# A change to a kernel

A Trainium2 kernel in raw Bass. Each change is traced through the code before it is run; then its result is given, and at the end why.

## The inputs

From the reference program:

~~~python
kernel_name = 'mk_xattn_seq_d2_seqx_r4_8f3493'
~~~

The reference program's inputs, by name, type and shape:

~~~text
x: float32 [2, 1024, 256]
ctx_768: float32 [2, 77, 192]
mask_BxS_bf0: bool [2, 1024]
mask_BxS2_bf0: bool [2, 77]
L0_xattn_ln1_g: float32 [256]
L0_xattn_ln1_b: float32 [256]
L0_xattn_ln2_g: float32 [256]
L0_xattn_ln2_b: float32 [256]
L0_xattn_ln3_g: float32 [256]
L0_xattn_ln3_b: float32 [256]
L0_xattn_sa_wq: float32 [256, 1024]
L0_xattn_sa_wk: float32 [256, 1024]
L0_xattn_sa_wv: float32 [256, 1024]
L0_xattn_sa_wo: float32 [1024, 256]
L0_xattn_sa_bo: float32 [256]
L0_xattn_ca_wq: float32 [256, 1024]
L0_xattn_ca_wk: float32 [192, 1024]
L0_xattn_ca_wv: float32 [192, 1024]
L0_xattn_ca_wo: float32 [1024, 256]
L0_xattn_ca_bo: float32 [256]
L0_xattn_ff_w1: float32 [256, 2048]
L0_xattn_ff_b1: float32 [2048]
L0_xattn_ff_w2: float32 [1024, 256]
L0_xattn_ff_b2: float32 [256]
L1_xattn_ln1_w: float32 [256]
L1_xattn_ln1_b: float32 [256]
L1_xattn_qkv_w: float32 [256, 768]
L1_xattn_qkv_b: float32 [768]
L1_xattn_proj_w: float32 [256, 256]
L1_xattn_proj_b: float32 [256]
L1_xattn_ln2_w: float32 [256]
L1_xattn_ln2_b: float32 [256]
L1_xattn_q_w: float32 [256, 256]
L1_xattn_q_b: float32 [256]
L1_xattn_k_w: float32 [192, 256]
L1_xattn_k_b: float32 [256]
L1_xattn_v_w: float32 [192, 256]
L1_xattn_v_b: float32 [256]
L1_xattn_out_w: float32 [256, 256]
L1_xattn_out_b: float32 [256]
L1_xattn_ln3_w: float32 [256]
L1_xattn_ln3_b: float32 [256]
L1_xattn_mlp1_w: float32 [256, 1024]
L1_xattn_mlp1_b: float32 [1024]
L1_xattn_mlp2_w: float32 [1024, 256]
L1_xattn_mlp2_b: float32 [256]
~~~

## The kernel

This version passes the check below. Parts that the changes do not touch are left out, as marked.

~~~python
from contextlib import ExitStack
import concourse.bass as bass
from concourse import mybir
F32 = mybir.dt.float32
F32R = mybir.dt.float32r
BF16 = mybir.dt.bfloat16
U8 = mybir.dt.uint8
ALU = mybir.AluOpType
ACT = mybir.ActivationFunctionType
AX = mybir.AxisListType
P = 128
B, T, D = 2, 1024, 256
# ... lines 13 to 15 left out
KD = D // P
KC, CW = 2, DC // 2
HEADS = 16
EPS = 1e-5
LOW = -1e30
HALF = 512
DMA = 16
QT = T // P
def fetch_early(sp, prefetch):
    for dst, src, sem in prefetch:
        sp.dma_start(dst, src).then_inc(sem, DMA)
def lin(g, b, per, k):
    return g * (2 * per) + (b * per + k)
class Step:
    def __init__(self, sem, n=0):
        self.sem, self.n = sem, n
# ... lines 32 to 36 left out
def attention(nc, name, cfg, hT, ident, ones, w, oT, spare=None, prefetch=()):
    G, dh, causal, biased = cfg["G"], cfg["dh"], cfg["causal"], cfg["biased"]
    wide = dh == 64
    NG = HEADS // G
    GD = G * dh
    KT = T // P
    NQ = 2 if wide else 1
    MROW = 64 if wide else 96
    QS = G if wide else G // 2
    VW = P // G
    SCALE = float(dh) ** -0.5
    NE = G * KT
    NP = 2 * G
    NADD = G * (KT - 2) if wide else 0
# ... lines 51 to 69 left out
    for kt in range(KT):
# ... lines 71 to 83 left out
        out, at, passed = [], 0, 0
# ... lines 85 to 116 left out
    def after(g, b):
        return (g, 1) if b == 0 else (g + 1, 0)
# ... lines 119 to 123 left out
        last = isinstance(g, int) and (g, b) == (NG - 1, 1)
        return lin(g, b, NCH, NF + (0 if last else NF) + c)
    def front_bank(g, b, i):
        return i % 2 if isinstance(g, int) and (g, b) == (0, 0) else (b * NCH + NF - NCH + i) % 2
    def den_bank(g, b, c):
        last = isinstance(g, int) and (g, b) == (NG - 1, 1)
        return (b * NCH + NF + (0 if last else NF) + c) % 2
    with ExitStack() as ctx:
        def sb(n, shape, dt=F32):
            return ctx.enter_context(nc.sbuf_tensor(f"{name}_{n}", shape, dt))
        def ps(n, shape):
            return ctx.enter_context(nc.psum_tensor(f"{name}_{n}", shape, F32))
        def sem(n):
            return ctx.enter_context(nc.semaphore(f"{name}_{n}"))
        q_stage = sb("q_stage", [P, 2, QS, NQ, T], F32R)
        k_stage = sb("k_stage", [P, 2, G, NQ, T], F32R)
        v_buf = sb("v_buf", [P, 2, KT, P])
        if wide:
            q_hi, q_lo = sb("q_hi", [P, T], F32R), sb("q_lo", [P, T], F32R)
            k_hi, k_lo = sb("k_hi", [P, T], F32R), sb("k_lo", [P, T], F32R)
        else:
            k_sum = sb("k_sum", [P, 2, HALF])
        p_buf = sb("p_buf", [P, NP, T])
        if spare is None:
            acc, recip = None, sb("recip", [P, T])
# ... lines 149 to 152 left out
            wq, wk = sb("wq", [P, KD, P]), sb("wk", [P, KD, P])
        else:
            wq, wk = [sb(n, [P, KD, HEADS // 2, 4, 32]) for n in ("wq", "wk")]
# ... lines 156 to 158 left out
        wv = sb("wv", [P, KD, GD])
        bv = sb("bv", [P, GD]) if biased else None
        mx = sb("mx", [P, 2, G, QT, 2])
        m_row = sb("m_row", [P, G, QT])
        m_hi = sb("m_hi", [P, G, QT], F32R)
        m_parts = sb("m_parts", [P, G, 2, QT])
        m_turned = sb("m_turned", [2 * G * QT, P], F32R)
        junk = sb("junk", [P, 2, HALF], BF16 if causal else F32) if biased else None
        front_ps = [ps(f"front{i}", [P, HALF]) for i in range(2)]
        score_ps = [ps(f"score{i}", [P, T]) for i in range(2)]
        out_ps = ps("out", [P, T])
        cleared = sem("cleared") if wide else None
        w_in = sem("w_in")
        front_full = sem("front_full")
        hi_done = sem("hi_done")
        drained = sem("drained")
        stage_in = sem("stage_in") if wide else None
        all_in = None if wide else sem("all_in")
        set_up = None if wide else sem("set_up")
        max_in = sem("max_in")
        m_step = sem("m_step")
        score_full = sem("score_full")
        exp_done = sem("exp_done")
        diag_done = sem("diag_done") if causal else None
        added = sem("added") if NADD else None
        pv_done = sem("pv_done")
# ... lines 185 to 187 left out
        def cols(ap, g, width, start=0):
            return ap[:, :, bass.ds(g * width + start, width)]
# ... lines 190 to 209 left out
        NS = len(stage_dmas(0)) if wide else 0
        NALL = 3 * 6 + 1
        ROWS = 2 * G // QS
        with nc.Block() as block:
# ... lines 214 to 231 left out
                def both(g, b):
                    g2, b2 = after(g, b)
                    last = isinstance(g2, int) and g2 == NG - 1
                    front(g2, b2, g2 + 1 if b2 == 1 and not last else None)
# ... lines 236 to 343 left out
                def front(g, b):
                    for _, it, i in FRONT:
                        front_item(g, b, it, i)
                def both(g, b):
                    for which, it, i in WOVEN:
                        if which == "back":
                            back_piece(g, b, it)
                        else:
                            front_item(*after(g, b), it, i)
                    denominators(g, b)
# ... lines 354 to 413 left out
                def front(g, b):
                    for _, it, i in FRONT:
                        front_item(g, b, it, i)
                def both(g, b):
                    for which, it, i in WOVEN:
                        if which == "back":
                            back_piece(g, b, it)
                        else:
                            front_item(*after(g, b), it, i)
# ... lines 423 to 427 left out
            def _(dve):
# ... lines 429 to 446 left out
                def front_item(g, b, item, i):
# ... lines 448 to 451 left out
                    if kind in ("q", "k"):
# ... lines 453 to 456 left out
                        if wide:
                            hi, lo = (k_hi, k_lo) if kind == "k" else (q_hi, q_lo)
                            dve.tensor_tensor(lo[:, at], fr[:], hi[:, at].bitcast(F32), ALU.subtract).then_inc(drained, 1)
                        elif kind == "q":
                            r = g * (G // 2) + item[2]
                            lo = q_stage[32:64, b, item[2], 0, at]
                            dve.scalar_tensor_tensor(out=lo, in0=fr[32:64, :], scalar=bq[32:64, r:r + 1],
                                                     in1=lo.bitcast(F32), op0=ALU.add, op1=ALU.subtract).then_inc(drained, 1)
                        else:
                            for h in range(2):
                                lo = k_stage[64:96, b, 2 * item[2] + h, 0, at]
# ... lines 468 to 471 left out
                    elif kind == "v":
                        dve.wait_ge(front_full, c + 1)
                        n = HALF // GD
                        src = fr[:, 0:n * GD].rearrange("p (t j d) -> p t j d", t=n, j=G)
                        dst = v_buf[:, b, item[1] * n:item[1] * n + n, :].rearrange("p t (j d) -> p t j d", j=G)
# ... lines 477 to 482 left out
                    elif kind == "m":
                        _, j, qt, half, width = item
# ... lines 485 to 507 left out
                def finish(g, b):
                    dst = oT[:, bass.ds(g, 1), b * T:(b + 1) * T] if not isinstance(g, int) else oT[:, g:g + 1, b * T:(b + 1) * T]
# ... lines 510 to 518 left out
                    else:
                        dve.wait_ge(pv_done, lin(g, b, KT, KT))
                        dve.reciprocal(recip[:], out_ps[:]).then_inc(norm, 1)
                        dve.wait_ge(norm, lin(g, b, 2, 1))
                        dve.stream_shuffle(recip[:], recip[:], [dh] * 32).then_inc(norm, 1)
                        dve.wait_ge(norm, lin(g, b, 2, 2))
                        dve.tensor_tensor(dst[:, 0], out_ps[:], recip[:], ALU.mult).then_inc(out_done, 1)
                def front(g, b):
                    for _, it, i in FRONT:
                        front_item(g, b, it, i)
                def both(g, b):
                    for which, it, i in WOVEN:
                        if which == "front":
                            front_item(*after(g, b), it, i)
                    finish(g, b)
                walk(dve, front, both, finish)
            @block.gpsimd
            def _(pool):
                if wide:
                    pool.memset(q_stage[:].bitcast(F32)[64:P, :, :, 1, :], 0.0).then_inc(cleared, 1)
                if causal:
                    def both(g, b):
                        for kt in range(KT):
                            for j in range(G):
                                i = kt * G + j
                                blk = p_buf[:, (b * NE + i) % NP, kt * P:(kt + 1) * P]
                                pool.wait_ge(exp_done, lin(g, b, NE, i + 1))
                                nc.gpsimd.affine_select(out=blk, in_=blk, compare_op=ALU.is_ge, fill=0.0, base=0,
                                                        pattern=[[1, P]], channel_multiplier=-1).then_inc(diag_done, 1)
                    walk(pool, lambda g, b: None, both, both)
                elif NADD:
                    def both(g, b):
                        for kt in range(1, KT - 1):
                            for j in range(G):
                                i = kt * G + j
                                cur = p_buf[:, (b * NE + i) % NP, :]
                                pool.wait_ge(exp_done, lin(g, b, NE, i + 1))
                                if kt == 1:
                                    first = isinstance(g, int) and (g, b) == (0, 0)
                                    if j == 0 and not first:
                                        pg, pb = (g, 0) if b == 1 else (g - 1, 1)
                                        pool.wait_ge(front_full, lin(pg, pb, NCH, 2 * NF + 2))
                                    prev = p_buf[:, (b * NE + i - G) % NP, :]
                                else:
                                    pool.wait_ge(added, lin(g, b, NADD, (kt - 2) * G + j + 1))
# ... lines 564 to 569 stand in the diff
    HR = P // dh
    QG = HEADS // HR
    PAIRS, CH = HEADS // 2, NT // HALF
    VW = 64 if wide else 32
    ROUNDS, SR = (PAIRS, CH) if wide else (CH, PAIRS)
    PQ = 1 if wide else HR // 2
    TQ = HALF // P
    U = 2 * TQ
    SCALE = float(dh) ** -0.5
    LAST = ROUNDS * SR
    def at(n):
        g, s = n
        return g + s // SR, s % SR
    def exists(n):
        g, s = at(n)
        return not isinstance(g, int) or 0 <= g < ROUNDS
    def chunk(n):
        g, s = at(n)
        return s if wide else g
    def pair(n):
        g, s = at(n)
        return g if wide else s
    def wait(eng, sem, n, k, per=1):
        g, s = n
        if isinstance(g, int):
            v = ((g * SR + s) + k) // per if per > 1 else g * SR + s + k
            if v > 0:
                eng.wait_ge(sem, v)
        else:
            assert per == 1
            eng.wait_ge(sem, g * SR + (s + k))
# ... lines 601 to 617 left out
    with ExitStack() as ctx:
        def sb(n, shape, dt=F32):
            return ctx.enter_context(nc.sbuf_tensor(f"{name}_{n}", shape, dt))
        def sem(n):
            return ctx.enter_context(nc.semaphore(f"{name}_{n}"))
        keys = sb("keys", [P, QG, HR, B, TC])
        v_all = sb("v_all", [P, PAIRS, B, 2, VW])
        w_in = kv["sem"]
# ... lines 626 to 630 left out
        cleared = sem("cleared")
        v_set = sem("v_set")
        with ExitStack() as ctx2:
            def sb2(n, shape, dt=F32):
                return ctx2.enter_context(nc.sbuf_tensor(f"{name}_{n}", shape, dt))
            DA = HEADS * dh
            wk, wv, bk, bv = kv["wk"], kv["wv"], kv.get("bk"), kv.get("bv")
            k_sb = sb2("k_sb", [P, 2, B, TC])
            own = sb2("own", [P, HR])
            VC = min(DA, HALF)
            NV = B * DA // VC
            kps = [ctx2.enter_context(nc.psum_tensor(f"{name}_kps{i}", [P, B, TC], F32)) for i in range(2)]
            vps = [ctx2.enter_context(nc.psum_tensor(f"{name}_vps{i}", [P, VC], F32)) for i in range(4)]
            with nc.Block() as block:
                NWD = 4 if biased else 2
                @block.gpsimd
                def _(pool):
                    pool.memset(own[:], 1.0).then_inc(made, 1)
                    pool.memset(v_all[:], 0.0).then_inc(cleared, 1)
                    pool.wait_ge(made, 1)
                    nc.gpsimd.affine_select(out=own[:], in_=own[:], compare_op=ALU.is_ge, fill=0.0, base=0,
                                            pattern=[[-dh, HR]], channel_multiplier=1).then_inc(made, 1)
                    pool.wait_ge(made, 2)
                    nc.gpsimd.affine_select(out=own[:], in_=own[:], compare_op=ALU.is_ge, fill=0.0, base=dh - 1,
                                            pattern=[[dh, HR]], channel_multiplier=-1).then_inc(made, 1)
                @block.tensor
                def _(pe):
                    pe.wait_ge(w_in, DMA * NWD)
                    for g in range(QG):
                        if g >= 2:
                            pe.wait_ge(k_out, g - 1)
                        for k in range(KC):
                            mm = pe.matmul(kps[g % 2][:], wk[0:CW, k, g * P:(g + 1) * P], ctxT[0:CW, :, k, 0:TC],
                                           start=(k == 0), stop=(k == KC - 1))
                        mm.then_inc(k_full, 1)
                    for i in range(NV):
                        b, c = i % B, i // B
                        for k in range(KC):
                            mm = pe.matmul(vps[i][0:TC, :], ctxT[0:CW, b, k, 0:TC], wv[0:CW, k, c * VC:(c + 1) * VC],
# ... lines 670 to 672 left out
                def _(act):
                    if biased:
                        act.wait_ge(w_in, DMA * NWD)
                    for g in range(QG):
                        act.wait_ge(k_full, g + 1)
                        if g >= 2:
                            act.wait_ge(k_set, B * (g - 1))
                        nc.scalar.activation(k_sb[:, g % 2], kps[g % 2][:], ACT.Identity,
                                             bias=bk[:, g:g + 1] if biased else 0.0).then_inc(k_out, 1)
                @block.vector
                def _(dve):
# ... lines 684 to 690 left out
                    NP_ = VC // dh // 2
# ... lines 692 to 701 left out
        wq = sb("wq", [P, KD, P if wide else D])
# ... lines 703 to 712 left out
        q_ps = ctx.enter_context(nc.psum_tensor(f"{name}_q_ps", [P, HALF], F32))
        s_ps = [ctx.enter_context(nc.psum_tensor(f"{name}_s_ps{i}", [P, 2, HALF], F32)) for i in range(2)]
        t_ps = ctx.enter_context(nc.psum_tensor(f"{name}_t_ps", [P, 2, HALF], F32))
        o_ps = ctx.enter_context(nc.psum_tensor(f"{name}_o_ps", [P, HALF], F32))
# ... lines 717 to 726 left out
        exp_done = sem("exp_done")
# ... lines 728 to 734 left out
        def scores(n):
            return s_ps[n[1] % 2][:, :, 0:TQ * TC].rearrange("p h (u k) -> p h u k", u=TQ)
# ... lines 737 to 745 left out
                def load_v(g):
                    sp.dma_start(v_cur[:], v_all[:, bass.ds(g, 1)].squeeze(1)).then_inc(v_in, DMA)
# ... lines 748 to 925 left out
        self.sem, self.base = sem, 0
# ... lines 927 to 932 left out
def project_norm(nc, shared, name, src, wts, loads, early, x, ln, hT, ident, out, prefetch=()):
    with ExitStack() as ctx:
        def sb(n, shape, dt=F32):
            return ctx.enter_context(nc.sbuf_tensor(f"{name}_{n}", shape, dt))
        KN = src.shape[1] if src is not None else 0
        wt, bias_b, lns = wts.get("w"), wts.get("bias"), wts["ln"]
# ... lines 939 to 944 left out
        prod = [ctx.enter_context(nc.psum_tensor(f"{name}_prod{i}", [P, GROUP, D], F32)) for i in range(2)]
        turned = [ctx.enter_context(nc.psum_tensor(f"{name}_turned{i}", [P, KD, HALF], F32)) for i in range(2)]
# ... lines 947 to 977 left out
            def _(pool):
                if KN:
                    pool.wait_ge(loaded.sem, loaded.since(DMA * len(loads)))
                    for i in range(NGRP):
                        at = slice(i * GROUP, (i + 1) * GROUP)
                        nc.gpsimd.tensor_tensor(x[:, at, :], x[:, at, :],
                                                bias_b[:].unsqueeze(1).to_broadcast((P, GROUP, D)),
                                                ALU.add).then_inc(x_ready.sem, 1)
# ... lines 986 to 1075 left out
def hidden_layer(nc, name, hT, w1, b1, gated, hid, prefetch=()):
# ... lines 1077 to 1079 left out
    with ExitStack() as ctx:
        def sem(n):
            return ctx.enter_context(nc.semaphore(f"{name}_{n}"))
        NB = 2 if gated else 1
        w = ctx.enter_context(nc.sbuf_tensor(f"{name}_w1", [P, 2, NB, KD, P], F32))
        w_hi, w_lo = [ctx.enter_context(nc.sbuf_tensor(f"{name}_w1_{n}", [P, 2, NB, KD, P], F32R)) for n in ("hi", "lo")]
        h_hi, h_lo = [ctx.enter_context(nc.sbuf_tensor(f"{name}_h_{n}", [P, KD, NT], F32R)) for n in ("hi", "lo")]
        bb = ctx.enter_context(nc.sbuf_tensor(f"{name}_b1", [P, 2, NB], F32))
        gate = ctx.enter_context(nc.sbuf_tensor(f"{name}_gate", [P, NC4, HALF], F32)) if gated else None
# ... lines 1089 to 1097 left out
        done = sem("done")
        last = done if gated else gelu
        def bank(u, c, n):
            return banks[4 * n + c] if gated else banks[4 * u + c]
        def walk(eng, tile):
            tile(0, 0, (0, 1))
            tile(0, 1, (1, 0))
            with eng.Fori(1, MT // 2 - 1, 1) as i:
                tile(i, 0, (i, 1))
                tile(i, 1, (i + 1, 0))
            tile(MT // 2 - 1, 0, (MT // 2 - 1, 1))
            tile(MT // 2 - 1, 1, None)
# ... lines 1110 to 1201 left out
def constants(nc, a, ident, ones, ctxT, key_mask, ctx_low, prefetch):
    with ExitStack() as ctx:
        def sb(n, shape, dt=F32):
            return ctx.enter_context(nc.sbuf_tensor(f"const_{n}", shape, dt))
        def sem(n):
            return ctx.enter_context(nc.semaphore(f"const_{n}"))
        c_in = sb("ctx", [P, B, DC])
        m_in = sb("mask", [P, B, QT], U8)
        r_in = sb("rmask", [P, B, TC], U8)
        ps = [ctx.enter_context(nc.psum_tensor(f"const_ps{i}", [P, HALF], F32)) for i in range(B)]
# ... lines 1212 to 1215 left out
        with nc.Block() as block:
            @block.sync
            def _(sp):
                with nc.allow_non_contiguous_dma("masks, once"):
                    sp.dma_start(c_in[0:TC], a["ctx_768"].rearrange("b t c -> t b c")).then_inc(loaded, DMA)
                    for b in range(B):
                        sp.dma_start(m_in[:, b, :], a["mask_BxS_bf0"][b].rearrange("(t p) -> p t", p=P)).then_inc(loaded, DMA)
                        sp.dma_start(r_in[:, b, :], a["mask_BxS2_bf0"][b:b + 1, :].to_broadcast((P, TC))).then_inc(loaded, DMA)
                    fetch_early(sp, prefetch)
                    sp.wait_ge(loaded, DMA * LOADS)
            @block.gpsimd
            def _(pool):
                pool.memset(ones[:], 1.0)
                pool.memset(ident[:], 0.0).then_inc(made, 1)
                pool.wait_ge(made, 1)
                nc.gpsimd.affine_select(out=ident[:], in_=ident[:], compare_op=ALU.not_equal, fill=1.0, base=0,
                                        pattern=[[-1, P]], channel_multiplier=1).then_inc(made, 1)
            @block.tensor
            def _(pe):
                pe.wait_ge(loaded, DMA * LOADS)
                pe.wait_ge(made, 2)
                for b in range(B):
                    for k in range(KC):
                        mm = pe.transpose(ps[b][0:CW, k * P:k * P + TC], c_in[0:TC, b, k * CW:(k + 1) * CW],
                                          ident[0:TC, 0:TC])
                    mm.then_inc(turned, 1)
            @block.vector
            def _(dve):
                dve.wait_ge(loaded, DMA * LOADS)
                dve.tensor_scalar(key_mask[:], m_in[:], -3e38, 3e38, ALU.mult, ALU.mult)
                dve.tensor_scalar(ctx_low[:], r_in[:], LOW, None, ALU.mult)
                for b in range(B):
                    dve.wait_ge(turned, b + 1)
                    for k in range(KC):
                        dve.tensor_copy(ctxT[0:CW, b, k, 0:TC], ps[b][0:CW, k * P:k * P + TC])
LOW_AT = [P * qt * (qt + 1) // 2 for qt in range(QT + 1)]
def causal_masks(nc, mask, low, spare_rows):
    with ExitStack() as ctx:
# ... lines 1254 to 1256 left out
        done = ctx.enter_context(nc.semaphore("low_done"))
        with nc.Block() as block:
            @block.sync
            def _(sp):
                for b in range(B):
                    sp.dma_start(rows[:, b, :], mask[b:b + 1, :].to_broadcast((P, T))).then_inc(loaded, DMA)
            @block.vector
            def _(dve):
                dve.memset(spare_rows, 0.0)
                dve.wait_ge(loaded, DMA * B)
                for b in range(B):
                    for qt in range(QT):
                        dve.tensor_scalar(low[:, b, LOW_AT[qt]:LOW_AT[qt + 1]], rows[:, b, 0:(qt + 1) * P], LOW, None,
                                          ALU.mult).then_inc(keys, 1)
            @block.gpsimd
            def _(pool):
                for b in range(B):
                    for qt in range(QT):
                        pool.wait_ge(keys, b * QT + qt + 1)
                        blk = low[:, b, LOW_AT[qt + 1] - P:LOW_AT[qt + 1]]
                        nc.gpsimd.affine_select(out=blk, in_=blk, compare_op=ALU.is_ge, fill=LOW, base=0,
                                                pattern=[[-1, P]], channel_multiplier=1).then_inc(done, 1)
                pool.wait_ge(done, B * QT)
def decoder_blocks(nc, a, out):
    L0 = {k[len("L0_xattn_"):]: v for k, v in a.items() if k.startswith("L0_")}
    L1 = {k[len("L1_xattn_"):]: v for k, v in a.items() if k.startswith("L1_")}
    def by_rows(ap, p=P):
        return ap.rearrange("(k p) n -> p k n", p=p)
# ... lines 1285 to 1289 left out
    out_dram = out.rearrange("b t d -> (b t) d").rearrange("(t p) d -> p t d", p=P)
    with ExitStack() as ctx:
        def keep(n, shape, dt=F32):
            return ctx.enter_context(nc.sbuf_tensor(n, shape, dt))
        def scoped(n, shape, dt=F32):
            return nc.sbuf_tensor(n, shape, dt)
        norm_sems = {n: Shared(ctx.enter_context(nc.semaphore(f"norm_{n}"))) for n in NORM_SEMS}
        norm_in = norm_sems["loaded"].sem
        kv_in = [ctx.enter_context(nc.semaphore(f"kv_in{i}")) for i in range(2)]
        ident, ones = keep("ident", [P, P]), keep("ones", [P, 64])
        ctxT = keep("ctxT", [P, B, KC, TC + 1])
        key_mask = keep("key_mask", [P, B, QT])
        ctx_low = keep("ctx_low", [P, B, TC])
        lns = keep("ln", [P, 2, KD])
        hT = keep("hT", [P, KD, NT])
        x = keep("x", [P, TT, D])
        def ln_loads(g, b):
            return [(lns[:, i, :], v.rearrange("(k p) -> p k", p=P), norm_in) for i, v in enumerate((g, b))]
        def norm_loads(wts, pieces, bias, ln):
            out = [(dst, src, norm_in) for dst, src in pieces]
            out.append((wts["bias"][:], row(bias).to_broadcast((P, D)), norm_in))
            return out + (ln_loads(*ln) if ln else [])
        first = [(x[:], x_dram, norm_in)] + ln_loads(L0["ln1_g"], L0["ln1_b"])
        constants(nc, a, ident, ones, ctxT, key_mask, ctx_low, first)
        project_norm(nc, norm_sems, "ln01", None, {"ln": lns}, first, True, x, True, hT, ident, None)
# ... lines 1315 to 1323 stand in the diff
                    kv = {"wk": wk, "wv": wv, "sem": kv_in[0]}
                    fetch_kv = [(wk[0:CW], by_rows(L0["ca_wk"], CW), kv_in[0]), (wv[0:CW], by_rows(L0["ca_wv"], CW), kv_in[0])]
                    loads = norm_loads(wts, [(w_out[:], by_rows(L0["sa_wo"]))], L0["sa_bo"], (L0["ln2_g"], L0["ln2_b"]))
                    project_norm(nc, norm_sems, "po0", oT, wts, loads + [(x[:], x_dram, norm_in)], False, x, True, hT, ident,
                                 None, fetch_kv)
                    loads = norm_loads(wts, [(w_out[:], by_rows(L0["ca_wo"]))], L0["ca_bo"], (L0["ln3_g"], L0["ln3_b"]))
                    cross_attention(nc, "ca0", wide, hT, ctxT, ident, kv, {"q": by_rows(L0["ca_wq"])}, oT, loads)
                project_norm(nc, norm_sems, "pc0", oT, wts, loads, True, x, True, hT, ident, None)
                loads = norm_loads(wts, [(w_out[:], by_rows(L0["ff_w2"]))], L0["ff_b2"], (L1["ln1_w"], L1["ln1_b"]))
                hidden_layer(nc, "ff0", hT, by_rows(L0["ff_w1"]), column(L0["ff_b1"]), True, oT, loads)
                project_norm(nc, norm_sems, "pf0", oT, wts, loads, True, x, True, hT, ident, None)
        thin = {"G": 4, "dh": 16, "biased": True}
        NG = HEADS // 4
        with scoped("w_out1", [P, NG, D]) as w_out, scoped("bias_out1", [P, D]) as bias_out, \
                scoped("o1", [P, NG, NT]) as oT:
            wts = {"w": w_out, "bias": bias_out, "ln": lns}
            def padded(ap):
                v = ap.rearrange("(g j d) n -> j d g n", g=NG, j=4)
                return [(w_out[32 * j:32 * j + 16, :, :], v[j]) for j in range(4)]
            loads = norm_loads(wts, padded(L1["proj_w"]), L1["proj_b"], (L1["ln2_w"], L1["ln2_b"]))
            with scoped("low", [P, B, LOW_AT[QT]], BF16) as low:
                causal_masks(nc, a["mask_BxS_bf0"], low, w_out[:])
                attention(nc, "sa1", {**thin, "causal": True}, hT, ident, ones,
                          {"q": by_rows(L1["qkv_w"]), "bq": column(L1["qkv_b"]),
                           "bv": row(L1["qkv_b"])[:, 2 * D:3 * D],
                           "head_rows": a["head_rows"], "key_bias": lambda b, kt: key_mask[:, b, kt:kt + 1],
                           "key_low": lambda b, qt, k0, n: low[:, b, LOW_AT[qt] + k0:LOW_AT[qt] + k0 + n]}, oT,
                          prefetch=loads)
            with scoped("wk1", [P, KC, D]) as wk, scoped("wv1", [P, KC, D]) as wv, \
                    scoped("bk1", [P, D // P]) as bk, scoped("bv1", [P, D]) as bv:
                kv = {"wk": wk, "wv": wv, "bk": bk, "bv": bv, "sem": kv_in[1]}
# ... lines 1355 to 1357 left out
                project_norm(nc, norm_sems, "po1", oT, wts, loads, True, x, True, hT, ident, None, fetch_kv)
# ... lines 1359 to 1362 left out
            project_norm(nc, norm_sems, "pc1", oT, wts, loads, True, x, True, hT, ident, None)
# ... lines 1364 to 1383 left out
    for name, value in inputs.items():
# ... lines 1385 to 1394 left out
~~~

## The check

Each version is built for the chip and then run in the instruction-level simulator with its race detector on. The run must end, and the outputs must be finite and agree with the reference within bounds. A version can fail by a data race, a semaphore race, a deadlock, NaN or inf, wrong values, a read of memory that it has not written, or a refusal by the build. The simulator fills memory that was never written with NaN and refuses most reads of bytes that still belong to an earlier tile. The race detector takes semaphore waits and drains, with what follows from them, as order. Queue order serves between TensorE's matmuls and transposes, except in the row-tile case below; on another engine it does not order a compute instruction's write after an earlier compute instruction's read, whatever the distance. It also counts as data races, when nothing orders them, two engines on one PSUM bank and 32-partition quadrant, reads included; two matmuls from different row tiles of one tiling mode into one bank and quadrant; and two Pool instructions in which different Q7 cores both read or both write the same 16 partitions, the cores being counted from each operand's start partition. A wait on an engine's compute instruction covers its earlier compute instructions. Most reads of SBUF or PSUM bytes last written under another tensor's name are refused, padding included.

## Change 1, to the kernel above

~~~diff
--- before.py
+++ after.py
@@ -564,6 +564,426 @@
                                     prev = acc[:, j, :]
                                 nc.gpsimd.tensor_tensor(acc[:, j, :], prev, cur, ALU.add).then_inc(added, 1)
                     walk(pool, lambda g, b: None, both, both)
+def wide_attention(nc, name, hT, ident, ones, w, oT, spare):
+    G, dh = 2, 64
+    NG = HEADS // G
+    KT = T // P
+    HALVES = 2
+    STEPS = HALVES * KT
+    NPB = 4
+    NBANK = 3
+    MROW = 64
+    SCALE = float(dh) ** -0.5
+    NADD = HALVES * (KT - 1)
+    GD = G * dh
+    def m(first, half):
+        return [("m", qt, half) for qt in range(first, first + 4)]
+    lanes = {
+        0: [("q", 0)], 1: [("k", 0)], 2: m(0, 0)[0:2], 3: [("k", 1)] + m(0, 0)[2:3], 4: m(0, 0)[3:4] + m(0, 1)[0:1],
+        5: m(0, 1)[1:2], 6: [("q", 1)] + m(0, 1)[2:3], 7: m(0, 1)[3:4], 8: m(4, 0)[0:2], 9: m(4, 0)[2:3],
+        10: [("v", 0)] + m(4, 0)[3:4], 11: m(4, 1)[0:1], 12: m(4, 1)[1:4], 13: [], 14: [("t",), ("v", 1)], 15: [],
+    }
+    DEN = {3: 1, 11: 0}
+    WIDTH = {"m": 2}
+    def at_step(s):
+        out = [("den", DEN[s])] if s in DEN else []
+        return out + lanes[s]
+    pro_pos, body_pos, n, k = {}, {}, 0, 0
+    for s in range(STEPS):
+        for item in at_step(s):
+            body_pos[item] = n
+            n += WIDTH.get(item[0], 1)
+            if item[0] != "den":
+                pro_pos[item] = k
+                k += WIDTH.get(item[0], 1)
+    NSLOT, NPRO = n, k
+    RING = -(-NSLOT // NBANK) * NBANK
+    assert NPRO % NBANK == 0 and NSLOT == NPRO + 2 and RING - NSLOT == 1
+    BASE = NPRO - 1
+    def after(g, b):
+        return (g, 1) if b == 0 else (g + 1, 0)
+    def is_first(g, b):
+        return isinstance(g, int) and (g, b) == (0, 0)
+    def is_last(g, b):
+        return isinstance(g, int) and (g, b) == (NG - 1, 1)
+    def passed(g, b, pos):
+        if is_first(g, b):
+            return NPRO + pos - (1 if pos > body_pos["den", 1] else 0)
+        return lin(g, b, NSLOT, BASE + pos)
+    def front_count(g, b, item):
+        if is_first(g, b):
+            return pro_pos[item]
+        pg, pb = (g, 0) if b == 1 else (g - 1, 1)
+        return passed(pg, pb, body_pos[item])
+    def front_bank(g, b, item, k=0):
+        pos = pro_pos[item] if is_first(g, b) else body_pos[item]
+        return (pos + k) % NBANK
+    TAIL = lin(NG - 1, 1, NSLOT, BASE)
+    def den_count(g, b, h):
+        if is_last(g, b):
+            return TAIL + 1 + h
+        if h == 0:
+            return passed(g, b, body_pos["den", 0])
+        g2, b2 = after(g, b)
+        if is_last(g2, b2):
+            return TAIL
+        return passed(g2, b2, body_pos["den", 1])
+    def den_bank(g, b, h):
+        if is_last(g, b):
+            return 1 + h
+        if h == 1 and is_last(*after(g, b)):
+            return 0
+        return body_pos["den", h] % NBANK
+    def sums(s):
+        return (KT - 1) * (s // KT) + max(s % KT, 1)
+    def walk(eng, front, both):
+        front(0, 0)
+        both(0, 0)
+        both(0, 1)
+        with eng.Fori(1, NG - 1, 1) as g:
+            both(g, 0)
+            both(g, 1)
+        both(NG - 1, 0)
+        both(NG - 1, 1)
+    def before(g, b):
+        return (g, 0) if b == 1 else (g - 1, 1)
+    with ExitStack() as ctx:
+        def sb(n, shape, dt=F32):
+            return ctx.enter_context(nc.sbuf_tensor(f"{name}_{n}", shape, dt))
+        def ps(n, shape):
+            return ctx.enter_context(nc.psum_tensor(f"{name}_{n}", shape, F32))
+        def sem(n):
+            return ctx.enter_context(nc.semaphore(f"{name}_{n}"))
+        q_stage = sb("q_stage", [P, 2, G, 2, T], F32R)
+        k_stage = sb("k_stage", [P, 2, G, 2, T], F32R)
+        v_buf = sb("v_buf", [P, 2, KT, P])
+        q_hi, k_hi, k_lo = [sb(n, [P, T], F32R) for n in ("q_hi", "k_hi", "k_lo")]
+        p_buf = sb("p_buf", [P, NPB, G, HALF])
+        flat = spare[:].rearrange("p t d -> p (t d)")
+        acc = flat[:, 0:2 * T].rearrange("p (h j n) -> p h j n", h=HALVES, j=G)
+        recip = flat[:, 2 * T:3 * T].rearrange("p (h n) -> p h n", h=HALVES)
+        q_lo = flat[:, 3 * T:4 * T].bitcast(F32R)
+        wq, wk, wv = sb("wq", [P, KD, P]), sb("wk", [P, KD, P]), sb("wv", [P, KD, GD])
+        mx = sb("mx", [P, 2, G, QT, 2])
+        m_row = sb("m_row", [P, G, QT])
+        m_hi = sb("m_hi", [P, G, QT], F32R)
+        m_parts = sb("m_parts", [P, G, 2, QT])
+        m_turned = sb("m_turned", [2 * G * QT, P], F32R)
+        front_ps = [ps(f"front{i}", [P, HALF]) for i in range(NBANK)]
+        score_ps = [ps(f"score{i}", [P, G, HALF]) for i in range(2)]
+        out_ps = ps("out", [P, HALF])
+        cleared = sem("cleared")
+        wqk_in, wv_in = sem("wqk_in"), sem("wv_in")
+        front_full = sem("front_full")
+        hi_done = sem("hi_done")
+        drained = sem("drained")
+        stage_in = sem("stage_in")
+        max_in = sem("max_in")
+        m_step = sem("m_step")
+        score_full = sem("score_full")
+        exp_done = sem("exp_done")
+        added = sem("added")
+        pv_done = sem("pv_done")
+        out_taken = sem("out_taken")
+        def cols(ap, g):
+            return ap[:, :, bass.ds(g * GD, GD)]
+        def k_copies(b):
+            out = []
+            for j in range(G):
+                r = slice(dh * j, dh * j + dh)
+                k = k_stage[:, b, j, :, :]
+                out.append((k[0:64, 0, :], k_hi[r, :]))
+                out.append((k[64:128, 0, :], k_hi[r, :]))
+                out.append((k[0:64, 1, :], k_lo[r, :]))
+            return out
+        def q_copies(b):
+            out = []
+            for j in range(G):
+                r = slice(dh * j, dh * j + dh)
+                q = q_stage[:, b, j, :, :]
+                out.append((q[0:64, 0, :], q_hi[r, :]))
+                out.append((q[0:64, 1, :], q_hi[r, :]))
+                out.append((q[64:128, 0, :], q_lo[r, :]))
+            return out
+        NS = 6 * G
+        NPROJ = 4
+        with nc.Block() as block:
+            @block.sync
+            def _(sp):
+                def load_qk(g):
+                    sp.dma_start(wq[:], cols(w["q"], g)).then_inc(wqk_in, DMA)
+                    sp.dma_start(wk[:], cols(w["k"], g)).then_inc(wqk_in, DMA)
+                def load_v(g):
+                    sp.dma_start(wv[:], cols(w["v"], g)).then_inc(wv_in, DMA)
+                def front(g, b, load=None):
+                    sp.wait_ge(drained, front_count(g, b, ("k", 1)) + 1)
+                    for dst, src in k_copies(b):
+                        sp.dma_start(dst.bitcast(F32), src.bitcast(F32)).then_inc(stage_in, DMA)
+                    sp.wait_ge(drained, front_count(g, b, ("q", 1)) + 1)
+                    for dst, src in q_copies(b):
+                        sp.dma_start(dst.bitcast(F32), src.bitcast(F32)).then_inc(stage_in, DMA)
+                    if load is not None:
+                        load_qk(load)
+                    sp.wait_ge(drained, front_count(g, b, ("t",)) + 1)
+                    for j in range(G):
+                        r = j * 2 * QT
+                        sp.dma_start(q_stage[MROW:MROW + 2, b, j, 1, :].bitcast(F32),
+                                     m_turned[r:r + 2 * QT, :].bitcast(F32)).then_inc(max_in, DMA)
+                    if load is not None:
+                        sp.wait_ge(drained, front_count(g, b, ("v", 1)) + 1)
+                        load_v(load)
+                def both(g, b):
+                    if is_last(g, b):
+                        return
+                    g2, b2 = after(g, b)
+                    front(g2, b2, g2 + 1 if b2 == 1 and not is_last(g2, b2) else None)
+                load_qk(0)
+                load_v(0)
+                sp.wait_ge(cleared, 2)
+                walk(sp, front, both)
+            @block.tensor
+            def _(pe):
+                def bank_free(g, b, item, k):
+                    if is_first(g, b):
+                        return max(pro_pos[item] + k - NBANK + 1, 0)
+                    pos = body_pos[item] + k - NBANK
+                    if pos < 0 and pos + RING >= NSLOT:
+                        pos -= NBANK
+                    pg, pb = before(g, b)
+                    if pos >= 0:
+                        return passed(pg, pb, pos) + 1
+                    if is_first(pg, pb):
+                        return NPRO + pos + 1
+                    return lin(pg, pb, NSLOT, BASE + pos + RING - NSLOT + 1)
+                def wait_drained(g, b, *counts):
+                    last = max(counts, key=lambda c: c(3, b)) if not isinstance(g, int) else max(counts, key=lambda c: c(g, b))
+                    value = last(g, b)
+                    if not isinstance(value, int) or value > 0:
+                        pe.wait_ge(drained, value)
+                def front_item(g, b, item):
+                    kind = item[0]
+                    free = [lambda g, b, k=k: bank_free(g, b, item, k) for k in range(2)]
+                    if kind == "m":
+                        _, qt, half = item
+                        wait_drained(g, b, free[0], lambda g, b: front_count(g, b, ("q", qt // 4)) + 1,
+                                     lambda g, b: front_count(g, b, ("k", half)) + 1)
+                    else:
+                        wait_drained(g, b, free[0])
+                    fr = front_ps[front_bank(g, b, item)]
+                    if kind in ("q", "k"):
+                        if item == ("q", 0):
+                            pe.wait_ge(wqk_in, (g + 1) * (2 * DMA))
+                        wt = wk if kind == "k" else wq
+                        at = b * T + item[1] * HALF
+                        for kd in range(KD):
+                            mm = pe.matmul(fr[:], wt[:, kd, :], hT[:, kd, at:at + HALF], start=(kd == 0), stop=(kd == KD - 1))
+                    elif kind == "v":
+                        if item == ("v", 0):
+                            pe.wait_ge(wv_in, (g + 1) * DMA)
+                        for t in range(4):
+                            at = b * T + (item[1] * 4 + t) * P
+                            for kd in range(KD):
+                                mm = pe.matmul(fr[:, t * GD:(t + 1) * GD], hT[:, kd, at:at + P], wv[:, kd, :],
+                                               start=(kd == 0), stop=(kd == KD - 1))
+                    elif kind == "m":
+                        for j in range(G):
+                            if j == 1:
+                                wait_drained(g, b, free[1])
+                            r = slice(dh * j, dh * j + dh)
+                            mm = pe.matmul(front_ps[front_bank(g, b, item, j)][:], q_hi[r, qt * P:(qt + 1) * P],
+                                           k_hi[r, half * HALF:(half + 1) * HALF], start=True, stop=True)
+                            if j == 0:
+                                mm.then_inc(front_full, 1)
+                    else:
+                        pe.wait_ge(m_step, lin(g, b, 3, 4))
+                        parts = m_parts[:].rearrange("p g s t -> p (g s t)")
+                        mm = pe.transpose(fr[0:2 * G * QT, 0:P], parts, ident[:])
+                    mm.then_inc(front_full, 1)
+                def scores(g, b, s):
+                    h, kt = divmod(s, KT)
+                    if s == 0:
+                        pe.wait_ge(stage_in, lin(g, b, DMA * NS, DMA * NS))
+                        pe.wait_ge(max_in, lin(g, b, DMA * G, DMA * G))
+                    if not (is_first(g, b) and s < 2):
+                        pe.wait_ge(exp_done, lin(g, b, STEPS, s - 1))
+                    for j in range(G):
+                        for part in range(2):
+                            mm = pe.matmul(score_ps[s % 2][:, j, :], k_stage[:, b, j, part, kt * P:(kt + 1) * P],
+                                           q_stage[:, b, j, part, h * HALF:(h + 1) * HALF], start=(part == 0), stop=(part == 1))
+                    mm.then_inc(score_full, 1)
+                def weighted(g, b, s0):
+                    h = s0 // KT
+                    if s0 % KT == 0:
+                        if s0 == 0:
+                            pe.wait_ge(drained, front_count(g, b, ("v", 1)) + 1)
+                        if not (is_first(g, b) and h == 0):
+                            pe.wait_ge(out_taken, lin(g, b, HALVES, h))
+                    pe.wait_ge(exp_done, lin(g, b, STEPS, s0 + 2))
+                    for s in (s0, s0 + 1):
+                        kt = s % KT
+                        for j in range(G):
+                            mm = pe.matmul(out_ps[64 * j:64 * j + 64, :], v_buf[:, b, kt, 64 * j:64 * j + 64],
+                                           p_buf[:, s % NPB, j, :], start=(kt == 0), stop=(kt == KT - 1), skip_group_check=True)
+                        mm.then_inc(pv_done, 1)
+                def denominators(g, b, h):
+                    c = den_count(g, b, h)
+                    pe.wait_ge(added, lin(g, b, NADD, (KT - 1) * (h + 1)))
+                    pe.wait_ge(drained, c)
+                    for j in range(G):
+                        mm = pe.matmul(front_ps[den_bank(g, b, h)][64 * j:64 * j + 64, :], ones[:, 0:64], acc[:, h, j, :],
+                                       start=True, stop=True)
+                    mm.then_inc(front_full, 1)
+                def front(g, b):
+                    for s in range(STEPS):
+                        for item in lanes[s]:
+                            front_item(g, b, item)
+                def both(g, b):
+                    for s in range(STEPS):
+                        scores(g, b, s)
+                        if s % 2:
+                            if s >= 3:
+                                weighted(g, b, s - 3)
+                            elif not is_first(g, b):
+                                weighted(*before(g, b), STEPS - 2)
+                        if s in DEN:
+                            if DEN[s] == 0:
+                                denominators(g, b, 0)
+                            elif not is_first(g, b):
+                                denominators(*before(g, b), 1)
+                        if not is_last(g, b):
+                            for item in lanes[s]:
+                                front_item(*after(g, b), item)
+                    if is_last(g, b):
+                        weighted(g, b, STEPS - 2)
+                        denominators(g, b, 1)
+                pe.wait_ge(cleared, 2)
+                walk(pe, front, both)
+            @block.scalar
+            def _(act):
+                def front_item(g, b, item):
+                    if item[0] not in ("q", "k"):
+                        return
+                    if item == ("q", 0) and not is_first(g, b):
+                        act.wait_ge(stage_in, lin(g, b, DMA * NS, 0))
+                    act.wait_ge(front_full, front_count(g, b, item) + 1)
+                    at = slice(item[1] * HALF, item[1] * HALF + HALF)
+                    dst = (k_hi if item[0] == "k" else q_hi)[:, at]
+                    nc.scalar.activation(dst, front_ps[front_bank(g, b, item)][:], ACT.Identity).then_inc(hi_done, 1)
+                def exponent(g, b, s):
+                    act.wait_ge(score_full, lin(g, b, STEPS, s + 1))
+                    if not (is_first(g, b) and s < NPB):
+                        act.wait_ge(pv_done, lin(g, b, STEPS, s - NPB + 1))
+                        act.wait_ge(added, lin(g, b, NADD, sums(s - NPB) if s >= NPB else sums(s + STEPS - NPB) - NADD))
+                    nc.scalar.activation(p_buf[:, s % NPB], score_ps[s % 2][:], ACT.Exp, scale=SCALE).then_inc(exp_done, 1)
+                def take(g, b, h):
+                    act.wait_ge(pv_done, lin(g, b, STEPS, KT * (h + 1)))
+                    at = slice(b * T + h * HALF, b * T + (h + 1) * HALF)
+                    dst = oT[:, g, at] if isinstance(g, int) else oT[:, bass.ds(g, 1), at].squeeze(1)
+                    nc.scalar.activation(dst, out_ps[:], ACT.Identity).then_inc(out_taken, 1)
+                def front(g, b):
+                    for s in range(STEPS):
+                        for item in lanes[s]:
+                            front_item(g, b, item)
+                def both(g, b):
+                    for s in range(STEPS):
+                        exponent(g, b, s)
+                        if s == 1 and not is_first(g, b):
+                            take(*before(g, b), 1)
+                        if s == KT + 1:
+                            take(g, b, 0)
+                        if not is_last(g, b):
+                            for item in lanes[s]:
+                                front_item(*after(g, b), item)
+                    if is_last(g, b):
+                        take(g, b, 1)
+                walk(act, front, both)
+            @block.vector
+            def _(dve):
+                kb = k_stage[:].bitcast(F32)
+                dve.memset(kb[MROW:P, :, :, 1, :], 0.0).then_inc(m_step, 1)
+                dve.wait_ge(m_step, 1)
+                dve.memset(kb[MROW:MROW + 2, :, :, 1, :], 1.0).then_inc(cleared, 1)
+                def front_item(g, b, item):
+                    kind = item[0]
+                    c = front_count(g, b, item)
+                    fr = front_ps[front_bank(g, b, item)]
+                    if kind in ("q", "k"):
+                        at = slice(item[1] * HALF, item[1] * HALF + HALF)
+                        if item == ("q", 0) and not is_first(g, b):
+                            dve.wait_ge(stage_in, lin(g, b, DMA * NS, 0))
+                        done = [("q", 0), ("k", 0), ("k", 1), ("q", 1)].index(item)
+                        dve.wait_ge(hi_done, lin(g, b, NPROJ, done + 1))
+                        hi, lo = (k_hi, k_lo) if kind == "k" else (q_hi, q_lo)
+                        dve.tensor_tensor(lo[:, at], fr[:], hi[:, at].bitcast(F32), ALU.subtract).then_inc(drained, 1)
+                    elif kind == "v":
+                        dve.wait_ge(front_full, c + 1)
+                        dve.tensor_copy(v_buf[:, b, item[1] * 4:item[1] * 4 + 4, :],
+                                        fr[:].rearrange("p (t d) -> p t d", t=4)).then_inc(drained, 1)
+                    elif kind == "m":
+                        _, qt, half = item
+                        for j in range(G):
+                            dve.wait_ge(front_full, c + j + 1)
+                            dve.tensor_reduce(mx[:, b, j, qt, half:half + 1], front_ps[front_bank(g, b, item, j)][:], AX.X,
+                                              ALU.max).then_inc(drained, 1)
+                    else:
+                        dve.wait_ge(drained, c)
+                        dve.tensor_tensor(m_row[:], mx[:, b, :, :, 0], mx[:, b, :, :, 1], ALU.max).then_inc(m_step, 1)
+                        dve.wait_ge(m_step, lin(g, b, 3, 2))
+                        dve.tensor_scalar(m_hi[:], m_row[:], -1.0, None, ALU.mult).then_inc(m_step, 1)
+                        dve.wait_ge(m_step, lin(g, b, 3, 3))
+                        dve.tensor_copy(m_parts[:, :, 0, :], m_hi[:].bitcast(F32))
+                        dve.scalar_tensor_tensor(out=m_parts[:, :, 1, :], in0=m_row[:], scalar=-1.0,
+                                                 in1=m_hi[:].bitcast(F32), op0=ALU.mult,
+                                                 op1=ALU.subtract).then_inc(m_step, 1)
+                        if not is_first(g, b):
+                            dve.wait_ge(max_in, lin(g, b, DMA * G, 0))
+                        dve.wait_ge(front_full, c + 1)
+                        dve.tensor_copy(m_turned[:], fr[0:2 * G * QT, 0:P]).then_inc(drained, 1)
+                def normalise(g, b, h):
+                    c = den_count(g, b, h)
+                    dve.wait_ge(front_full, c + 1)
+                    dve.reciprocal(recip[:, h, :], front_ps[den_bank(g, b, h)][:]).then_inc(drained, 1)
+                    dve.wait_ge(drained, c + 1)
+                    dve.wait_ge(out_taken, lin(g, b, HALVES, h + 1))
+                    at = slice(b * T + h * HALF, b * T + (h + 1) * HALF)
+                    dst = oT[:, g, at] if isinstance(g, int) else oT[:, bass.ds(g, 1), at].squeeze(1)
+                    dve.tensor_tensor(dst, dst, recip[:, h, :], ALU.mult)
+                def front(g, b):
+                    for s in range(STEPS):
+                        for item in lanes[s]:
+                            front_item(g, b, item)
+                def both(g, b):
+                    for s in range(STEPS):
+                        if s in DEN:
+                            if DEN[s] == 0:
+                                normalise(g, b, 0)
+                            elif not is_first(g, b):
+                                normalise(*before(g, b), 1)
+                        if not is_last(g, b):
+                            for item in lanes[s]:
+                                front_item(*after(g, b), item)
+                    if is_last(g, b):
+                        normalise(g, b, 1)
+                walk(dve, front, both)
+            @block.gpsimd
+            def _(pool):
+                pool.memset(q_stage[:].bitcast(F32)[MROW:P, :, :, 1, :], 0.0).then_inc(cleared, 1)
+                def both(g, b):
+                    for s in range(STEPS):
+                        h, kt = divmod(s, KT)
+                        if kt == 0:
+                            continue
+                        pool.wait_ge(exp_done, lin(g, b, STEPS, s + 1))
+                        cur = p_buf[:, s % NPB]
+                        if kt == 1:
+                            if not is_first(g, b):
+                                pool.wait_ge(front_full, den_count(*before(g, b), h) + 1)
+                            prev = p_buf[:, (s - 1) % NPB]
+                        else:
+                            pool.wait_ge(added, lin(g, b, NADD, sums(s) - 1))
+                            prev = acc[:, h]
+                        nc.gpsimd.tensor_tensor(acc[:, h], prev, cur, ALU.add).then_inc(added, 1)
+                walk(pool, lambda g, b: None, both)
 def cross_attention(nc, name, cfg, hT, ctxT, ident, kv, w, oT, prefetch=()):
     dh, biased = cfg["dh"], cfg["biased"]
     wide = dh == 64
@@ -1315,9 +1735,8 @@
         wide = {"G": 2, "dh": 64, "biased": False}
         NG = HEADS // 2
         with scoped("o0", [P, NG, NT]) as oT:
-            attention(nc, "sa0", {**wide, "causal": False}, hT, ident, ones,
-                      {"q": by_rows(L0["sa_wq"]), "k": by_rows(L0["sa_wk"]), "v": by_rows(L0["sa_wv"]),
-                       "key_bias": lambda b, kt: 0.0}, oT, spare=x)
+            wide_attention(nc, "sa0", hT, ident, ones,
+                           {"q": by_rows(L0["sa_wq"]), "k": by_rows(L0["sa_wk"]), "v": by_rows(L0["sa_wv"])}, oT, x)
             with scoped("w_out0", [P, NG, D]) as w_out, scoped("bias_out0", [P, D]) as bias_out:
                 wts = {"w": w_out, "bias": bias_out, "ln": lns}
                 with scoped("wk0", [P, KC, HEADS * 64]) as wk, scoped("wv0", [P, KC, HEADS * 64]) as wv:
~~~

### Trace

1. Hunks.
- Hunk 1 adds `wide_attention`. It has three one-bank `front_ps`, two two-bank `score_ps` and a one-bank `out_ps`. `p_buf` has 4 slots. `acc`, `recip` and `q_lo` are laid over `spare`. New slot counts drive `front_full` and `drained`. Other semaphores include `hi_done`, `stage_in`, `max_in`, `m_step`, `exp_done`, `added`, `pv_done` and `out_taken`.
- Hunk 2 makes layer 0 call it with `x` as `spare`.

2. Slot table. Body positions: q0 0, k0 1, m 2-5, den1 6, k1 7, m 8-15, q1 16, m 17-26, v0 27, m 28-29, den0 30, m 31-38, t 39, v1 40. So NSLOT = 41, NPRO = 39, RING = 42, BASE = 38, and the asserts hold. Body (0,0) has no den1, so it uses 40 slots and ends at 79. `lin(0,1,41,38)` = 79 agrees. PE, DVE and `at_step` all take the denominator before the lane items, so counts and positions match. An m item increments `front_full` twice and `drained` twice.

3. Is a front bank reused too early? `bank_free` looks 3 positions back. In a middle body, position 2 gives -1, and -1+42 >= 41 turns it into -4, which is slot 38 of the previous body, bank 2. That is right, since slot 41 does not exist.
After the prologue the same branch gives `NPRO + pos + 1` = 36 for position 2. The last bank 2 user there is prologue position 38 (v1), which needs 39. Is this a race? The item is ("m",0,0), and `wait_drained` takes the maximum with `front_count(g, b, ("k", half)) + 1` = 40+1 = 41. That covers 39, so it closes.
Position 9 in the first body looks back to the absent 6 and waits for 46. That is k1 at position 7, already issued, so there is neither a cycle nor an early write. Positions 0 and 1 wait for 37 and 38, prologue slots 36 and 37, correct.

4. Row tiles. The two m matmuls use SBUF rows 0-63 and 64-127, so they are different row tiles. They write adjacent banks p and p+1. Bank p next goes to p+3, with `wait_drained(g, b, free[1])` before j=1. The drain read lies between every two slots of a bank, so nothing between row tiles rests on queue order.

5. Denominators. den1 is bank 0 and den0 is bank 0. PE waits `drained >= c`, so every earlier slot is free. First body den0: 39+30-1 = 68, with 39+29 = 68 drains before it. Last body: (7,0) h=1 at TAIL bank 0, then TAIL+1 bank 1, then TAIL+2 bank 2. DVE uses the same functions. No disagreement.

6. PSUM space and sharing: 3+4+1 = 8 banks, which fits. `score_ps[s % 2]` waits `exp_done` s-1, meaning step s-2 is done; at s=0 of a later body that is the previous step 14. `out_ps` waits `out_taken` 2·index+h. ACT takes h=0 after exponent 9, and PE starts h=1 at s=11. Its two column halves lie in different quadrants, so the start flag of one spares the other. The front bank's ACT and DVE reads are parted by `hi_done`, in order q0, k0, k1, q1 on both.

7. `p_buf` loop. Exponent s waits `pv_done` s-3 and `sums(s-4)`. sums(0)=1, sums(7)=7, sums(8)=8, sums(15)=14. For s=0 of a later body, 11-14 = -3, hence 11 of the previous 14, which read slot 12%4 = 0. Right. Can it lock? Exponent 2 of a body needs previous `pv_done` 15, issued by PE at s=1, whose `exp_done` 16 is already due. Exponent 11 needs 8, issued at s=9. PE scores 11 needs exponent 9. No cycle.

8. Pool. For kt=1 it overwrites `acc[:, h]` after `front_full` of the preceding body's denominator h. For h=1 that is den1, issued at s=3, while Pool needs it at s=9. PE's den1 waits `added` 14 of the preceding body, all before. Later sums wait `sums(s) - 1`, and both reads and writes stay on the same partitions.

9. Staging. `cleared` 2 needs both engines, and SP and PE wait for it. k part 1 has rows 64-65 at 1 and 66-127 at 0; q part 1 has rows 66-127 at 0 and rows 64-65 from `m_turned`. Part 0 is filled on all 128 rows by copies. PE waits 12·16 on `stage_in` and 2·16 on `max_in`. Copies for the next front start only after its k1 drained, and PE issued `scores(…, 0)` before that, so no other increments can meet the wait. `k_stage[b]` was last read two bodies earlier, before that k1 matmul. `q_lo`, `k_lo`, `k_hi` and `q_hi` are rewritten after `stage_in` at q0, and ACT's `front_full` wait follows the m reads.
The product is k_hi·q_hi + k_hi·q_lo + k_lo·q_hi plus both parts of -m. `m_parts` order (g, s, t) turns into rows 16j+8s+t, matching the two destination rows.

10. DVE hazards on its own queue. The final `dve.tensor_tensor(dst, dst, recip[:, h, :], ALU.mult)` has no increment. Can the next `reciprocal` overwrite `recip[:, h]` during that read? Later drains follow it, PE waits `drained >= c` before the next denominator, and DVE waits that `front_full`. For the tail, the TAIL+1 slot's reciprocal comes after the (7,0) multiply and PE waits TAIL+2. Covered. `m_row`, `m_hi` and `m_parts` reuse: PE's transpose waited the old `m_step`, and DVE waited that transpose's `front_full`. `m_step` runs 1, then 2, 3, 4 in the first front, and +3 per front.

11. Weights. `load_qk` follows q1 drained, which is after k1; `load_v` follows v1. Group g+1 is loaded in front (g,1), and waits are (g+1)·32 and (g+1)·16. `v_buf[b]` was last read at s=1, while v0 comes at s=10, so DVE's `front_full` wait orders it.

12. Spare and space. `x` is 4096 fp32 per partition if TT = 16; acc 2048, recip 1024, q_lo 1024, disjoint. `po0` reloads `x` from `x_dram`. Each part is written before its first read, under the name `x`. SBUF shrinks by the old 4 KiB `q_lo`; `p_buf` stays 16 KiB.

13. Operands. Pool touches only SBUF. `normalise` reads one PSUM input. DVE pairs of SBUF inputs start at the same partition. Each matmul output is at most 512 columns.

14. Weighing. No fault was found. The riskiest access is the first bank 2 write of front (0,1), whose own bank count is three short; the k0 drain wait of 41 closes it. What remains is builder behaviour over `spare` views and loop expressions. The forecast is a pass.

Verdict before the run: it passes the check (chance of passing: 87 in 100).

### Result

The version passed the check. It also gave the right result on a Trainium2 chip.

## Why change 1 passed

A near version failed with a data race:

~~~text
RaceCondition: Single-core race (core 0)
READ(sa0_m_parts) without proper synchronization with prior op WRITE(sa0_m_parts) which is DVE instruction #104, but this READ is only synchronized with DVE instructions through #103.
Prior Instruction I-3013 : DVE TensorCopy wait:S[sa0_m_step]>=3 out=[dt.float32@sa0_m_parts_set:[[32, 128], [16, 2], [1, 8]]] in=[dt.float32@sa0_m_hi_set:[[16, 128], [1, 16]]] 
[cut]
~~~

From that version to this one (the hunks that bear on the fault; 4 others are left out):

~~~diff
--- before.py
+++ after.py
@@ -790,5 +796,5 @@
                                 mm.then_inc(front_full, 1)
                     else:
-                        pe.wait_ge(m_step, lin(g, b, 3, 3))
+                        pe.wait_ge(m_step, lin(g, b, 3, 4))
                         parts = m_parts[:].rearrange("p g s t -> p (g s t)")
                         mm = pe.transpose(fr[0:2 * G * QT, 0:P], parts, ident[:])
~~~

PE's transpose of `m_parts` could most easily have broken. `m_step` reaches 1 from the start-up memset. In front (0,0), `m_row` raises it to 2, `m_hi` to 3 and the `scalar_tensor_tensor` into `m_parts[:, :, 1, :]` to 4. The `tensor_copy` into `m_parts[:, :, 0, :]` has no increment. The line `pe.wait_ge(m_step, lin(g, b, 3, 4))` therefore waits for the last writer, and by the check's rule a wait on an engine's compute instruction covers its earlier compute instructions, the copy included. Each front adds 3, as does `lin`.

The near version waited `lin(g, b, 3, 3)`, reached once `m_hi` is written. The message names the copy as the writer (I-3013, DVE #104, itself waiting `sa0_m_step>=3`) and says the read is synchronized only through #103. The reader's instruction is cut off, but the printed code reads `m_parts` only in the PE transpose, whose wait is the differing line. The deciding rule is in the message and the check: a read must be ordered after the instruction that writes.

The 4 other hunks are not printed, so they cannot be checked here; the printed line alone accounts for the message. What the near version does on a chip was not run.

The trace in hindsight. The forecast was right. Step 10 came nearest: it counted "`m_step` runs 1, then 2, 3, 4 in the first front", but used the transpose's wait only for buffer reuse and never set 4 against `lin(g, b, 3, 4)`, nor noted that the copy has no increment. Step 14 named the bank 2 wait of 36 against 39 as riskiest; its sums hold (k0 gives 41), but the near version failed elsewhere.

Step 4 is false in "Bank p next goes to p+3": position 38's bank 2 is next used at position 2 of the following body, five slots later, as step 3's wrap implies.

Step 12 rests on left-out lines for TT. The pass settles the builder doubt over `spare` views and loop expressions.

To carry over. When one engine builds a buffer in several compute instructions and only some increment, count the semaphore from its start-up value and check that the reader's wait reaches the count raised by the last writer or by a later compute instruction of that engine.
